# A change to a kernel

A Trainium2 kernel in Tile for eight cores. Each change is traced through the code before it is run; then its result is given, and at the end why.

## The inputs

From the reference program:

~~~python
kernel_name = 'mk_adaln_d1_jaxref_r8_597daf'
~~~

The reference program's inputs, by name, type and shape, before any split over the cores:

~~~text
L0_attn_x: bfloat16 [4, 512, 128]
L0_attn_emb_weight: bfloat16 [32, 16]
L0_attn_qkv_w: bfloat16 [3072, 128]
L0_attn_o_w: bfloat16 [128, 1024]
L0_ffn_router_w: bfloat16 [160, 128]
L0_ffn_expert_bias: bfloat16 [160]
L0_ffn_w_gate: bfloat16 [160, 64, 128]
L0_ffn_w_down: bfloat16 [160, 128, 64]
L0_ffn_w_gate_shared: bfloat16 [64, 128]
L0_ffn_w_down_shared: bfloat16 [128, 64]
L0_c: bfloat16 [4, 128]
L0_wmod: bfloat16 [128, 768]
~~~

## The kernel

This version passes the check below.

~~~python
import numpy as np
import ml_dtypes
from concourse import mybir
import concourse.bass as bass
BF = mybir.dt.bfloat16
F32 = mybir.dt.float32
I32 = mybir.dt.int32
AF = mybir.ActivationFunctionType
OP = mybir.AluOpType
AX = mybir.AxisListType
OKSUM = 128 * 32 + 16 * 512
LOWS = [0, 1, 2, 3, 4, 5, 6, 7, 8, 12, 16, 23, 32, 46, 64, 91]
def input_shard_spec():
    return {
        "L0_attn_x": (("core_a", "core_b"), None, None),
        "L0_c": (("core_a", "core_b"), None),
    }
def _bucket(rel):
    a = abs(rel)
    b = max(k for k in range(16) if LOWS[k] <= a)
    return b + (16 if rel > 0 else 0)
def _bias_select():
    d = np.zeros((2, 32, 512), np.float32)
    for half, s in ((0, 1), (1, -1)):
        far = 31 if s > 0 else 15
        for n in range(511):
            d[half, _bucket(s * (255 - n)), n] += 1.0
            d[half, far, n] -= 1.0
    return d
def kernel(tc, ins, outs):
    nc = tc.nc
    bf16 = ml_dtypes.bfloat16
    eye = np.eye(128, dtype=np.float32)
    c_sel = nc.inline_tensor(_bias_select().astype(bf16), name="c_sel")
    c_perm = nc.inline_tensor(np.stack([np.concatenate([eye[::-1], eye], 1), np.concatenate([eye, eye[::-1]], 1)]).astype(bf16), name="c_perm")
    c_eye = nc.inline_tensor(eye.astype(bf16), name="c_eye")
    c_selx = nc.inline_tensor(np.repeat(eye[0:32, 0:32], 64, axis=1).astype(bf16), name="c_selx")
    x = ins["L0_attn_x"]
    cv = ins["L0_c"]
    wmod = ins["L0_wmod"]
    qkv = ins["L0_attn_qkv_w"]
    o_w = ins["L0_attn_o_w"]
    emb = ins["L0_attn_emb_weight"]
    rw = ins["L0_ffn_router_w"]
    eb = ins["L0_ffn_expert_bias"]
    wg = ins["L0_ffn_w_gate"].rearrange("e i h -> (e i) h")
    wd = ins["L0_ffn_w_down"]
    wgs = ins["L0_ffn_w_gate_shared"]
    wds = ins["L0_ffn_w_down_shared"]
    b_dram = nc.dram_tensor("b_scr", [16, 512], F32)
    e_dram = nc.dram_tensor("e_scr", [16, 512], BF)
    c_dram = [nc.dram_tensor(f"c_scr{t}", [160, 128], BF) for t in range(2)]
    from contextlib import ExitStack
    ET = mybir.EngineType
    with ExitStack() as st:
        cst = st.enter_context(tc.sbuf_pool(name="cst", bufs=1))
        wrk = st.enter_context(tc.sbuf_pool(name="wrk", bufs=3))
        prg = st.enter_context(tc.sbuf_pool(name="prg", bufs=6))
        srg = st.enter_context(tc.sbuf_pool(name="srg", bufs=20))
        big = st.enter_context(tc.psum_pool(name="big", bufs=2))
        st.enter_context(tc.manual_schedule(engines={ET.PE, ET.Activation, ET.DVE, ET.Pool, ET.SP}))
        st_a = ExitStack()
        epl = st_a.enter_context(tc.sbuf_pool(name="epl", bufs=1))
        pp = st.enter_context(tc.psum_pool(name="pp", bufs=1))
        wup = cst.tile([128, 512], BF, name="wup")
        nc.vector.memset(wup[:], 0.0)
        pe_half = nc.tensor.snap(nc.tensor.partition_id() % 2)
        pe_t = [nc.tensor.snap(64 - 64 * pe_half), nc.tensor.snap(64 * pe_half)]
        xt = cst.tile([128, 4, 128], BF, name="xt")
        nc.sync.dma_start(out=xt[:], in_=x[0].rearrange("(a p) d -> p a d", p=128))
        cT = cst.tile([128, 1], BF, name="cT")
        nc.scalar.dma_start(out=cT[:], in_=cv.rearrange("o d -> d o"))
        nc.scalar.preload_act_table_set("natural_log_exp_and_others")
        sel = cst.tile([32, 2, 512], BF, name="sel")
        nc.gpsimd.dma_start(out=sel[:], in_=c_sel.rearrange("o p f -> p o f"))
        em = cst.tile([32, 16], BF, name="em")
        nc.gpsimd.dma_start(out=em[:], in_=emb[:, :])
        p_half = nc.gpsimd.snap(nc.gpsimd.partition_id() % 2)
        p_blk = [nc.gpsimd.snap(p_half * (3 - 2 * t) + t) for t in range(2)]
        perm = cst.tile([128, 256], BF, name="perm")
        nc.gpsimd.dma_start(out=perm[:], in_=c_perm[bass.ds(p_half, 1), :, :].rearrange("o p f -> p (o f)"))
        wm = cst.tile([128, 768], BF, name="wm")
        nc.sync.dma_start(out=wm[:], in_=wmod[:, :])
        wq = cst.tile([128, 3072], BF, name="wq")
        for j in range(3):
            nc.sync.dma_start_transpose(out=wq[:, 1024 * j:1024 * j + 1024].unsqueeze(1), in_=qkv[1024 * j:1024 * j + 1024, :])
        wgT = cst.tile([128, 10240], BF, name="wgT")
        wdT = cst.tile([128, 80, 128], BF, name="wdT")
        wdY = cst.tile([128, 80, 64], BF, name="wdY")
        owT = cst.tile([128, 8, 128], BF, name="owT")
        rwT = cst.tile([128, 160], BF, name="rwT")
        wgsT = cst.tile([128, 64], BF, name="wgsT")
        xres = cst.tile([128, 2, 128], BF, name="xres")
        def swap_a(eng, k0, k1):
            eng.tensor_copy(wdY[64:128, 8 * k0:8 * k1, :], wdT[0:64, 8 * k0:8 * k1, 64:128])
        def swap_b(eng, k):
            eng.tensor_copy(wdT[0:64, 8 * k:8 * k + 8, 64:128], wdT[64:128, 8 * k:8 * k + 8, 0:64])
            eng.tensor_copy(wdT[64:128, 8 * k:8 * k + 8, 0:64], wdY[64:128, 8 * k:8 * k + 8, :])
        def warm(pool, tag, n):
            wps = pool.tile([128, 512], F32, name="wps", tag=tag)
            for _ in range(n):
                nc.tensor.matmul(wps[:], lhsT=wup[:, 0:128], rhs=wup[:], start=True, stop=True)
        one_k = cst.tile([1, 128], BF, name="one_k")
        one_c = cst.tile([128, 1], F32, name="one_c")
        madd = cst.tile([128, 4], F32, name="madd")
        V = cst.tile([128, 4, 16, 65], BF, name="V")
        nc.vector.memset(one_k[:], 1.0)
        eps = cst.tile([128, 1], F32, name="eps")
        nc.vector.memset(eps[:], 1e-5)
        nhalf = cst.tile([128, 4], F32, name="nhalf")
        nc.vector.memset(nhalf[:], -0.5)
        nc.vector.memset(one_c[:], 1.0)
        nc.vector.memset(madd[:], 0.0)
        nc.vector.memset(madd[:, 1::2], 1.0)
        nc.vector.memset(V[:, :, :, 64:65], 1.0)
        cex = cst.tile([128, 1], F32, name="cex")
        crec = cst.tile([128, 1], F32, name="crec")
        sc32 = cst.tile([128, 1], F32, name="sc32")
        schl = cst.tile([128, 2], BF, name="schl")
        schl_b = cst.tile([128, 2, 128], BF, name="schl_b")
        modg = cst.tile([128, 2, 128], F32, name="modg")
        gsgn = cst.tile([128, 2, 128], F32, name="gsgn")
        gate = cst.tile([128, 2, 128], F32, name="gate")
        modc = cst.tile([128, 4], F32, name="modc")
        st1 = cst.tile([128, 4, 6], F32, name="st1")
        mv1 = cst.tile([128, 4, 2], F32, name="mv1")
        rs1 = cst.tile([128, 4], F32, name="rs1")
        xn = cst.tile([128, 4, 128], BF, name="xn")
        hT = cst.tile([128, 512], BF, name="hT")
        hTq = cst.tile([128, 256], BF, name="hTq")
        warm(big, "big", 3)
        e_ps = pp.tile([16, 512], F32, name="e_ps", tag="a")
        nc.tensor.matmul(e_ps[:], lhsT=em[:], rhs=sel[:, bass.ds(pe_half, 1), :].rearrange("p o f -> p (o f)"), start=True, stop=True)
        warm(big, "big", 1)
        e_sb = cst.tile([16, 512], BF, name="e_sb")
        nc.scalar.activation(cex[:], cT[:], AF.Exp, scale=-1.0)
        for a in range(4):
            nc.vector.bn_stats(st1[:, a, :], xt[:, a, :])
        for a in range(4):
            nc.vector.bn_aggr(mv1[:, a, :], st1[:, a, :])
        nc.vector.tensor_scalar(cex[:], cex[:], 1.0, None, OP.add)
        nc.vector.reciprocal(crec[:], cex[:])
        nc.vector.tensor_mul(sc32[:], cT[:], crec[:])
        nc.vector.tensor_copy(schl[:, 0:1], sc32[:])
        nc.vector.tensor_sub(schl[:, 1:2], sc32[:], schl[:, 0:1])
        nc.scalar.activation(rs1[:], mv1[:, :, 1], AF.Ln, bias=eps[:])
        nc.scalar.activation(rs1[:], rs1[:], AF.Exp, scale=-0.5)
        nc.scalar.activation(e_sb[:], e_ps[:], AF.Exp)
        nc.gpsimd.dma_start(out=e_dram[:, :], in_=e_sb[:])
        nc.gpsimd.tensor_scalar(schl_b[:], schl[:].unsqueeze(2).to_broadcast([128, 2, 128]), 2.0, None, OP.mult)
        modc_ps = pp.tile([128, 4], F32, name="modc_ps", tag="k")
        for n, j in enumerate((0, 1, 3, 4)):
            for z in range(2):
                nc.tensor.matmul(modc_ps[:, n:n + 1], lhsT=wm[:, 128 * j:128 * j + 128], rhs=schl[:, z:z + 1], start=(z == 0), stop=(z == 1))
        warm(big, "big", 1)
        wps = big.tile([128, 512], F32, name="wps", tag="big")
        nc.tensor.matmul(wps[:, 0:256], lhsT=wup[:, 0:128], rhs=wup[:, 0:256], start=True, stop=True)
        nmr = cst.tile([128, 1], F32, name="nmr")
        nc.vector.tensor_scalar(nmr[:], mv1[:, 3, 0:1], rs1[:, 3:4], -1.0, OP.mult, OP.mult)
        for a in range(3):
            nc.vector.tensor_scalar(xn[:, a, :], xt[:, a, :], mv1[:, a, 0:1], rs1[:, a:a + 1], OP.subtract, OP.mult)
        nc.scalar.activation(xn[:, 3, :], xt[:, 3, :], AF.Identity, scale=rs1[:, 3:4], bias=nmr[:])
        nc.vector.tensor_add(modc[:], modc_ps[:], madd[:])
        hq_ps = pp.tile([128, 256], F32, name="hq_ps", tag="q")
        h_ps = [pp.tile([128, 256], F32, name=f"h_ps{z}", tag="va"[z]) for z in range(2)]
        for a in range(4):
            xa = xn[:, bass.ds(pe_half * (3 - 2 * a) + a, 1), :].rearrange("p o d -> p (o d)")
            if a < 2:
                nc.tensor.matmul(hq_ps[:, 128 * a:128 * a + 128], lhsT=xa, rhs=perm[:, 128:256], start=True, stop=True)
            nc.tensor.matmul(h_ps[a // 2][:, 128 * (a % 2):128 * (a % 2) + 128], lhsT=xa, rhs=perm[:, 0:128], start=True, stop=True)
        warm(big, "big", 1)
        nc.scalar.activation(hTq[:], hq_ps[:], AF.Identity, scale=modc[:, 1:2], bias=modc[:, 0:1])
        for z in range(2):
            nc.vector.tensor_scalar(hT[:, 256 * z:256 * z + 256], h_ps[z][:], modc[:, 1:2], modc[:, 0:1], OP.mult, OP.add)
        idn = cst.tile([128, 128], BF, name="idn")
        nc.sync.dma_start(out=idn[:], in_=c_eye[:, :])
        idn32 = cst.tile([128, 128], F32, name="idn32")
        ebias = cst.tile([1, 160], BF, name="ebias")
        nc.sync.dma_start(out=ebias[:], in_=eb[:].unsqueeze(0))
        wds_n = cst.tile([128, 64], BF, name="wds_n")
        nc.sync.dma_start(out=wds_n[:], in_=wds[:, :])
        selx = cst.tile([32, 32, 64], BF, name="selx")
        nc.sync.dma_start(out=selx[:].rearrange("p e i -> p (e i)"), in_=c_selx[:, :])
        E = epl.tile([128, 16, 384], BF, name="E")
        base = e_dram[:, :]
        for g in range(4):
            src = bass.AP(base.tensor, 4 * g * 512, [[1, 128], [512, 4], [1, 384]])
            nc.sync.dma_start(out=E[:, 4 * g:4 * g + 4, :], in_=src)
        nc.sync.dma_start_transpose(out=owT[:], in_=o_w[:, :])
        nc.sync.dma_start_transpose(out=rwT[:].unsqueeze(1), in_=rw[:, :])
        nc.sync.dma_start_transpose(out=wgsT[:].unsqueeze(1), in_=wgs[:, :])
        nc.sync.dma_start_transpose(out=wgT[:].unsqueeze(1), in_=wg[:, :])
        wd_flat = wd[:, :, :]
        for k in (0, 40):
            nc.sync.dma_start_transpose(
                out=wdT[:, k:k + 40, :].rearrange("p k d -> p (k d)").unsqueeze(1),
                in_=bass.AP(wd_flat.tensor, 16384 * k, [[128, 5120], [1, 128]]))
        QT = cst.tile([128, 8, 256], BF, name="QT")
        KT = cst.tile([128, 8, 512], BF, name="KT")
        aT = cst.tile([128, 8, 2, 128], BF, name="aT")
        rec = cst.tile([128, 8, 2, 2, 1], F32, name="rec")
        Pt, Av, As, Tp, Sp = {}, {}, {}, {}, {}
        ORD = [(1, 0, 2, 3), (2, 1, 0, 3)]
        def evac(eng, out, in_):
            if eng is nc.scalar:
                nc.scalar.activation(out, in_, AF.Copy)
            else:
                eng.tensor_copy(out, in_)
        def proj_q(p, eng=nc.vector):
            q_ps = pp.tile([128, 256], F32, name="q_ps", tag="v" if p == 1 else "q")
            nc.tensor.matmul(q_ps[:], lhsT=wq[:, 128 * p:128 * p + 128], rhs=hTq[:], start=True, stop=True)
            evac(eng, QT[:, p, :], q_ps[:])
        def proj_k(p):
            k_ps = pp.tile([128, 512], F32, name="k_ps", tag="k")
            nc.tensor.matmul(k_ps[:], lhsT=wq[:, 1024 + 128 * p:1024 + 128 * p + 128], rhs=hT[:], start=True, stop=True)
            nc.vector.tensor_copy(KT[:, p, :], k_ps[:])
        def proj_v(a, g, eng, tag="v"):
            v_ps = pp.tile([128, 8, 64], F32, name="v_ps", tag=tag)
            nc.tensor.matmul(v_ps[:], lhsT=hT[:, 128 * a:128 * a + 128], rhs=wq[:, 2048 + 512 * g:2048 + 512 * g + 512], start=True, stop=True)
            pend.append((eng, V[:, a, 8 * g:8 * g + 8, 0:64], v_ps[:]))
        pend = []
        def evac_v():
            while pend:
                evac(*pend.pop(0))
        def scores(i, slots=range(4)):
            t, p = divmod(i, 8)
            if i not in Sp:
                Sp[i] = big.tile([128, 2, 4, 128], F32, name="s_ps", tag="big")
                Pt[i] = prg.tile([128, 2, 4, 128], BF, name="P", tag="p2")
            for s_ in slots:
                ka = ORD[t][s_]
                for h in range(2):
                    nc.tensor.matmul(
                        Sp[i][:, h, s_, :],
                        lhsT=KT[64 * h:64 * h + 64, p, 128 * ka:128 * ka + 128],
                        rhs=QT[64 * h:64 * h + 64, p, 128 * t:128 * t + 128], start=True, stop=True)
        def expo(i, a=0, b=4):
            nc.scalar.activation(Pt[i][:, :, a:b, :], Sp[i][:, :, a:b, :], AF.Exp, scale=0.125)
        def emul(i):
            t, p = divmod(i, 8)
            P = Pt[i]
            Eb = E[:, 2 * p:2 * p + 2, :].rearrange("p h (s q) -> p h s q", q=128)
            if i < 5:
                nc.gpsimd.tensor_mul(P[:, :, 0:2, :], P[:, :, 0:2, :], Eb[:, :, 0:2, :])
            elif t == 0:
                nc.gpsimd.tensor_mul(P[:, :, 0, :], P[:, :, 0, :], Eb[:, :, 0, :])
            else:
                nc.gpsimd.tensor_mul(P[:, :, 0, :], P[:, :, 0, :], Eb[:, :, 0, :])
        def emul_v(i):
            t, p = divmod(i, 8)
            P = Pt[i]
            Eb = E[:, 2 * p:2 * p + 2, :].rearrange("p h (s q) -> p h s q", q=128)
            b = 3 if t else 2
            nc.vector.tensor_mul(P[:, :, 1:b, :], P[:, :, 1:b, :], Eb[:, :, 1:b, :])
        def av_mm(i):
            t, p = divmod(i, 8)
            P = Pt[i]
            avb = pp.tile([128, 512], F32, name="av", tag="v" if i >= 5 and i % 2 else "a")
            av = avb[:, 0:130].rearrange("p (h d) -> p h d", h=2)
            Av[i] = av
            if i >= 5:
                nc.tensor.matmul(avb[:, 256:384], lhsT=wup[:, 0:128], rhs=wup[:, 0:128], start=True, stop=True)
            for h in range(2):
                for n, s_ in enumerate((3, 2, 1, 0)):
                    nc.tensor.matmul(av[:, h, :], lhsT=P[:, h, s_, :], rhs=V[:, ORD[t][s_], 2 * p + h, :], start=(n == 0), stop=(n == 3))
        def norm(i):
            t, p = divmod(i, 8)
            av = Av[i]
            nc.vector.reciprocal(rec[:, p, t], av[:, :, 64:65])
            As[i] = wrk.tile([128, 2, 64], BF, name="a_sb")
            nc.vector.tensor_mul(As[i][:], av[:, :, 0:64], rec[:, p, t].to_broadcast([128, 2, 64]))
        def transp_mm(i, a_sb):
            t_ps = pp.tile([128, 128], F32, name="t_ps", tag="q")
            nc.tensor.matmul(t_ps[:], lhsT=a_sb[:].rearrange("p h d -> p (h d)"), rhs=perm[:, 128:256], start=True, stop=True)
            Tp[i] = t_ps
        def transp_evac(i, eng):
            t, p = divmod(i, 8)
            evac(eng, aT[:, p, t, :], Tp[i][:])
        rw32 = cst.tile([128, 160], F32, name="rw32")
        wdsT = cst.tile([64, 128], BF, name="wdsT")
        spread = cst.tile([128, 2, 192], BF, name="spread")
        cntE = cst.tile([16, 1], F32, name="cntE")
        ejk = cst.tile([16, 512], BF, name="ejk")
        lok = cst.tile([128, 32], F32, name="lok")
        cnt = cst.tile([128, 1], F32, name="cnt")
        okf = cst.tile([1, 1], I32, name="okf")
        att, xps, lgp, cbp, acc, Su, Ct = {}, {}, {}, {}, {}, {}, {}
        def gates():
            modg_ps = pp.tile([128, 2, 128], F32, name="modg_ps", tag="a")
            for n, j in enumerate((2, 5)):
                for z in range(2):
                    nc.tensor.matmul(modg_ps[:, n, :], lhsT=schl_b[:, z, :], rhs=wm[:, 128 * j:128 * j + 128], start=(z == 0), stop=(z == 1))
            nc.scalar.activation(modg[:], modg_ps[:], AF.Copy)
        def gate_ops(k, z):
            if z == 0:
                nc.gpsimd.tensor_scalar(gsgn[:, k, :], modg[:, k, :], 0.0, -0.5, OP.is_ge, OP.add)
            if z == 1:
                nc.gpsimd.tensor_mul(gate[:, k, :], modg[:, k, :], gsgn[:, k, :])
            if z == 2:
                nc.gpsimd.tensor_scalar(gate[:, k, :], gate[:, k, :], 0.25, 2.0, OP.max, OP.mult)
            if z == 3:
                nc.gpsimd.tensor_mul(gate[:, k, :], gate[:, k, :], gsgn[:, k, :])
        def aside(i):
            if i in (1, 2, 3):
                gate_ops(0, i - 1)
            if i == 7:
                gate_ops(0, 3)
            if i == 10:
                nc.gpsimd.tensor_copy(rw32[:], rwT[:])
            if i in (5, 6):
                t = i - 5
                nc.gpsimd.tensor_copy(xres[:, t, :], xt[:, bass.ds(p_blk[t], 1), :].rearrange("p o d -> p (o d)"))
            if i == 8:
                nc.gpsimd.tensor_copy(idn32[:], idn[:])
            if i == 9:
                nc.gpsimd.memset(spread[:], 0.0)
                nc.gpsimd.tensor_copy(spread[:, :, 64:128], idn[:].rearrange("p (m r) -> p r m", r=2))
            if i == 8:
                ds_ps = pp.tile([64, 128], BF, name="ds_ps", tag="k")
                nc.tensor.transpose(ds_ps[:], wds_n[:], idn[:])
                nc.vector.tensor_copy(wdsT[:], ds_ps[:])
        x1 = cst.tile([128, 2, 128], F32, name="x1")
        st2 = cst.tile([128, 2, 6], F32, name="st2")
        mv2 = cst.tile([128, 2, 2], F32, name="mv2")
        rs2 = cst.tile([128, 2], F32, name="rs2")
        xn2 = cst.tile([128, 2, 128], F32, name="xn2")
        hhi = cst.tile([128, 2, 128], BF, name="hhi")
        hfu = cst.tile([128, 2, 128], F32, name="hfu")
        prb = cst.tile([128, 2, 160], F32, name="prb")
        prz = cst.tile([128, 2, 160], F32, name="prz")
        msk = prz
        mx8 = cst.tile([128, 2, 8], F32, name="mx8")
        sm = cst.tile([128, 2], F32, name="sm")
        rsm = cst.tile([128, 2], F32, name="rsm")
        cmb = cst.tile([128, 2, 160], BF, name="cmb")
        cbT = cst.tile([128, 2, 128], BF, name="cbT")
        cb0 = cst.tile([32, 2, 128], BF, name="cb0")
        ssh = cst.tile([64, 2, 128], BF, name="ssh")
        xsh = cst.tile([128, 2, 128], F32, name="xsh")
        xhl = cst.tile([128, 2, 2, 128], BF, name="xhl")
        NS = 16
        PICKED = (0,)
        def ptile(shape, dt, name):
            return pp.tile(shape, dt, name=name, tag="k")
        def oproj(t, ps):
            if t not in att:
                att[t] = pp.tile([128, 128], F32, name=f"att{t}", tag="ka"[t])
            for p in ps:
                nc.tensor.matmul(att[t][:], lhsT=aT[:, p, t, :], rhs=owT[:, p, :], start=(p == 0), stop=(p == 7))
        def x1_stage(t):
            nc.vector.tensor_mul(x1[:, t, :], att[t][:], gate[:, 0, :])
            nc.vector.tensor_add(x1[:, t, :], x1[:, t, :], xres[:, t, :])
            nc.vector.bn_stats(st2[:, t, :], x1[:, t, :])
            nc.vector.bn_aggr(mv2[:, t, :], st2[:, t, :])
        def rstd(t, eng):
            r = rs2[:, t:t + 1]
            if eng is nc.scalar:
                nc.scalar.activation(r, mv2[:, t, 1:2], AF.Ln, bias=eps[:])
                nc.scalar.activation(r, r, AF.Exp, scale=-0.5)
            else:
                nc.gpsimd.tensor_scalar(r, mv2[:, t, 1:2], 1e-5, None, OP.add)
                nc.gpsimd.tensor_tensor(r, r, nhalf[:, 0:1], OP.pow)
        def xn_stage(t):
            nc.vector.tensor_scalar(xn2[:, t, :], x1[:, t, :], mv2[:, t, 0:1], rs2[:, t:t + 1], OP.subtract, OP.mult)
        def x2_mm(t):
            xps[t] = ptile([128, 128], F32, f"x2_ps{t}")
            nc.tensor.transpose(xps[t][:], xn2[:, t, :], idn32[:])
        def x2_evac(t):
            nc.vector.tensor_scalar(hfu[:, t, :], xps[t][:], modc[:, 3:4], modc[:, 2:3], OP.mult, OP.add)
            nc.vector.tensor_copy(hhi[:, t, :], hfu[:, t, :])
        def lg_mm(t):
            lgp[t] = ptile([128, 160], F32, f"lg_ps{t}")
            nc.tensor.matmul(lgp[t][:], lhsT=one_k[:], rhs=ebias[:], start=True, stop=False)
            nc.tensor.matmul(lgp[t][:], lhsT=hfu[:, t, :], rhs=rw32[:], start=False, stop=True)
        def lg_post(t):
            nc.vector.max(mx8[:, t, :], lgp[t][:])
            nc.vector.match_replace(prz[:, t, :], mx8[:, t, :], lgp[t][:], -3.0e38)
        def mask(t):
            nc.vector.tensor_scalar(msk[:, t, :], prz[:, t, :], -2.9e38, None, OP.is_le)
        def probs(t):
            nc.scalar.activation(prb[:, t, :], lgp[t][:], AF.Tanh, scale=0.5)
        def cmb_vec(t):
            nc.vector.scalar_tensor_tensor(cmb[:, t, :], prb[:, t, :], 1.0, msk[:, t, :], OP.add, OP.mult, accum_out=sm[:, t:t + 1])
        def cmb_mm(t):
            cbp[t] = ptile([128, 2, 128], BF, f"cb_ps{t}")
            nc.tensor.transpose(cbp[t][:, 0, :], cmb[:, t, 2 * NS:160], idn[:])
            nc.tensor.transpose(cbp[t][0:32, 1, :], cmb[:, t, 0:2 * NS], idn[:])
        def cb_evac(t, eng=nc.sync):
            nc.vector.tensor_copy(cb0[:, t, :], cbp[t][0:32, 1, :])
            eng.dma_start(out=bass.AP(c_dram[t][:, :].tensor, 128 * 128, [[128, 16], [2048, 2], [1, 128]]), in_=cb0[:, t, :])
            nc.vector.tensor_copy(cbT[:, t, :], cbp[t][:, 0, :])
            eng.dma_start(out=bass.AP(c_dram[t][:, :].tensor, 0, [[128, 64], [8192, 2], [1, 128]]), in_=cbT[:, t, :])
        def fetch(t, c, eng=nc.sync):
            C = crg.tile([128, 16, 128], BF, name="C", tag="c4")
            Ct[t, c] = C
            for par in range(2):
                off = par * 8192 + (c - 1) * 2048 if c else 16384 + par * 2048
                src = bass.AP(c_dram[t][:, :].tensor, off, [[0, 64], [128, 16], [1, 128]])
                (nc.sync if par else eng).dma_start(out=C[64 * par:64 * par + 64, :, :], in_=src)
        Ups = {}
        def silu(t, g):
            nc.scalar.activation(Su[t, g][:], Ups[t, g][:], AF.Silu)
        def up(t, g, act=True):
            Su[t, g] = srg.tile([128, 8, 128], BF, name="S", tag="s2")
            u_ps = big.tile([128, 8, 128], F32, name="u_ps", tag="big")
            Ups[t, g] = u_ps
            for j in range(8):
                p = 8 * g + j
                nc.tensor.matmul(u_ps[:, j, :], lhsT=wgT[:, 128 * p:128 * p + 128], rhs=hhi[:, t, :], start=True, stop=True)
            if act:
                silu(t, g)
        csp = {}
        def pick(t, g):
            for z in range(2):
                cs_ps = pp.tile([128, 4, 128], F32, name="cs_ps", tag="qv"[z])
                csp[t, g, z] = cs_ps
                for j in range(4):
                    p = 8 * g + 4 * z + j
                    nc.tensor.matmul(cs_ps[:, j, :], lhsT=selx[:, 2 * p:2 * p + 2, :], rhs=cb0[:, t, :], start=True, stop=True)
        def weigh(t, g, zs=range(2)):
            S = Su[t, g]
            if t == 0 and g in PICKED:
                if (t, g, 0) not in csp:
                    pick(t, g)
                for z in zs:
                    cs_ps = csp[t, g, z]
                    nc.vector.tensor_mul(S[:, 4 * z:4 * z + 4, :], S[:, 4 * z:4 * z + 4, :], cs_ps[:])
            else:
                o = 8 * (g % 2)
                nc.vector.tensor_mul(S[:], S[:], Ct[t, g // 2][:, o:o + 8, :])
        def down(t, g):
            if g == 0:
                acc[t] = pp.tile([128, 128], F32, name=f"acc{t}", tag="ak"[t])
            for j in range(8):
                p = 8 * g + j
                nc.tensor.matmul(acc[t][:], lhsT=Su[t, g][:, j, :], rhs=wdT[:, p, :], start=(p == 0), stop=(p == 79))
        sps = {}
        def shared_up():
            sh_ps = ptile([64, 2, 128], F32, "sh_ps")
            nc.tensor.matmul(sh_ps[:], lhsT=wgsT[:], rhs=hhi[:], start=True, stop=True)
            nc.scalar.activation(ssh[:], sh_ps[:], AF.Silu)
        def shared_down():
            sps[0] = ptile([128, 2, 128], F32, "os_ps")
            for t in range(2):
                nc.tensor.matmul(sps[0][:, t, :], lhsT=ssh[:, t, :], rhs=wdsT[:], start=True, stop=True)
        def shared_add():
            nc.vector.tensor_mul(xsh[:], sps[0][:], gate[:, 1:2, :].to_broadcast([128, 2, 128]))
            nc.gpsimd.tensor_add(xsh[:], xsh[:], x1[:])
            nc.gpsimd.tensor_copy(xhl[:, 0, :, :], xsh[:])
            nc.gpsimd.tensor_sub(xhl[:, 1, :, :], xsh[:], xhl[:, 0, :, :])
            nc.vector.tensor_scalar(rsm[:], sm[:], 2e-9, 0.4, OP.add, OP.mult)
            nc.vector.reciprocal(rsm[:], rsm[:])
        def finish(t):
            yv, av, gv = yn[:, t, :], acc[t][:], gate[:, 1, :]
            yv, gv = [w.rearrange("p (d r) -> p d r", r=2) for w in (yv, gv)]
            nc.vector.scalar_tensor_tensor(yv, av.rearrange("p (r d) -> p d r", r=2), rsm[:, t:t + 1], gv, OP.mult, OP.mult)
        zps = {}
        def place(par, src, start, stop):
            for t in range(2):
                nc.tensor.matmul(zps[par][:], lhsT=spread[:, par, bass.ds(pe_t[t], 128)], rhs=src[:, t, :], start=start and t == 0, stop=stop and t == 1)
        def residual():
            for par in range(2):
                zps[par] = pp.tile([128, 128], F32, name="z_ps", tag="qv"[par])
                place(par, xhl[:, 0, :, :], True, False)
                place(par, xhl[:, 1, :, :], False, False)
        def interleave(yout):
            for par in range(2):
                place(par, yn, False, True)
                evac((nc.vector, nc.scalar)[par], yout[:, par, :], zps[par][:])
        def range_check(k):
            if k == 0:
                nc.vector.tensor_scalar(ejk[:], e_sb[:], 1e-10, None, OP.is_ge)
                nc.vector.scalar_tensor_tensor(ejk[:], e_sb[:], 1e10, ejk[:], OP.is_le, OP.mult, accum_out=cntE[:])
                recf = rec[:].rearrange("p a b c o -> p (a b c o)")
                nc.vector.tensor_scalar(lok[:], recf, 1e-30, None, OP.is_ge)
                nc.vector.scalar_tensor_tensor(lok[:], recf, 1e20, lok[:], OP.is_le, OP.mult, accum_out=cnt[:])
            else:
                ok_ps = ptile([1, 1], F32, "ok_ps")
                nc.tensor.matmul(ok_ps[:], lhsT=cnt[:], rhs=one_c[:], start=True, stop=False)
                nc.tensor.matmul(ok_ps[:], lhsT=cntE[:], rhs=one_c[0:16, :], start=False, stop=True)
                nc.vector.tensor_copy(okf[:], ok_ps[:])
        proj_q(0, nc.scalar)
        for z in range(2):
            k_ps = pp.tile([128, 256], F32, name="k_ps", tag="ka"[z])
            nc.tensor.matmul(k_ps[:], lhsT=wq[:, 1024:1152], rhs=hT[:, 256 * z:256 * z + 256], start=True, stop=True)
            nc.vector.tensor_copy(KT[:, 0, 256 * z:256 * z + 256], k_ps[:])
        proj_q(1)
        scores(0)
        expo(0)
        proj_k(1)
        proj_v(0, 0, nc.scalar, "a")
        proj_v(1, 0, nc.scalar)
        evac_v()
        emul(0)
        for i in range(16):
            if i > 0:
                expo(i)
            evac_v()
            if 4 <= i:
                transp_evac(i - 4, nc.vector if i < 12 else nc.scalar)
            if i < 6:
                proj_k(i + 2)
                proj_q(i + 2)
            if i + 1 < 16:
                scores(i + 1)
            if i >= 6:
                emul_v(i - 1)
            if i == 13:
                rstd(0, nc.scalar)
                xn_stage(0)
            if i == 14:
                lg_mm(0)
            if i == 11:
                oproj(0, range(8))
                x1_stage(0)
            if i == 0:
                gates()
            if i >= 2:
                av_mm(i - 2)
                if i == 13:
                    x2_mm(0)
                    x2_evac(0)
                if i == 14:
                    lg_post(0)
                    mask(0)
                if i == 15:
                    up(0, 0, False)
                norm(i - 2)
            if i >= 3:
                transp_mm(i - 3, As[i - 3])
            if i < 6:
                proj_v((2, 3, 0, 1, 2, 3)[i], (0, 0, 1, 1, 1, 1)[i], nc.vector if i == 0 else nc.scalar)
            if i > 0:
                emul(i)
            aside(i)
        A, B = 0, 1
        nc.scalar.preload_act_table_set("silu_and_others")
        probs(0)
        silu(A, 0)
        up(A, 1)
        cmb_vec(0)
        transp_evac(12, nc.vector)
        av_mm(14)
        emul_v(15)
        norm(14)
        cmb_mm(0)
        transp_mm(13, As[13])
        for z in range(4):
            gate_ops(1, z)
        cb_evac(0)
        transp_evac(13, nc.vector)
        up(A, 2)
        av_mm(15)
        norm(15)
        transp_mm(14, As[14])
        transp_evac(14, nc.vector)
        for k in range(2):
            swap_a(nc.gpsimd, k, k + 1)
            swap_b(nc.gpsimd, k)
        up(A, 3)
        transp_mm(15, As[15])
        transp_evac(15, nc.vector)
        oproj(1, range(7))
        range_check(0)
        up(A, 4)
        oproj(1, [7])
        x1_stage(1)
        st_a.close()
        crg = st.enter_context(tc.sbuf_pool(name="crg", bufs=8, reuse_waits="tile"))
        y = cst.tile([128, 2, 128], BF, name="y")
        yn = cst.tile([128, 2, 128], BF, name="yn")
        y2 = cst.tile([128, 2, 128], BF, name="y2")
        for c in range(5):
            fetch(A, c)
        rstd(1, nc.gpsimd)
        swap_a(nc.vector, 2, 5)
        for k in range(2, 5):
            swap_b(nc.gpsimd, k)
        up(A, 5)
        weigh(A, 0, [0])
        range_check(1)
        xn_stage(1)
        weigh(A, 0, [1])
        up(A, 6)
        up(A, 7)
        x2_mm(1)
        x2_evac(1)
        down(A, 0)
        lg_mm(1)
        probs(1)
        lg_post(1)
        up(A, 8)
        mask(1)
        cmb_vec(1)
        up(A, 9)
        cmb_mm(1)
        cb_evac(1)
        swap_a(nc.vector, 5, 10)
        for c in range(5):
            fetch(B, c)
        for k in range(5, 10):
            swap_b(nc.gpsimd, k)
        ops = {"u": up, "w": weigh, "d": down, "p": pick}
        seq = ("wA1 uB0 s0 wA2 wA3 uB1 dA1 s1 dA2 wA4 uB2 dA3 s2 wA5 uB3 dA4 wA6 uB4 dA5 wA7 uB5 dA6 uB6 dA7 wA8 uB7 wA9 uB8 dA8 wB0 uB9 dB0 wB1 dA9 dB1 "
               "wB2 wB3 dB2 wB4 dB3 wB5 dB4 wB6 dB5 wB7 dB6 wB8 dB7 wB9 r dB8 f0 dB9 f1")
        for w in seq.split():
            if w[0] in ops:
                ops[w[0]]("AB".index(w[1]), int(w[2]))
            elif w == "r":
                residual()
            elif w[0] == "s":
                (shared_up, shared_down, shared_add)[int(w[1])]()
            else:
                finish(int(w[1]))
        interleave(y)
        okv = nc.values_load(okf[0:1, 0:1], min_val=0, max_val=16384)
        with tc.If(okv < OKSUM):
            eb_ps = ptile([16, 512], F32, "eb_ps")
            nc.tensor.matmul(eb_ps[:], lhsT=em[:], rhs=sel[:, bass.ds(pe_half, 1), :].rearrange("p o f -> p (o f)"), start=True, stop=True)
            eb_sb = prg.tile([16, 512], F32, name="eb_sb", tag="p2")
            nc.vector.tensor_copy(eb_sb[:, 0:512], eb_ps[:])
            nc.sync.dma_start(out=b_dram[:, :], in_=eb_sb[:, 0:512])
            bbase = b_dram[:, :]
            for p in range(8):
                a_sb = [wrk.tile([128, 2, 64], BF, name="a_sb") for _ in range(2)]
                for h in range(2):
                    B = prg.tile([128, 512], F32, name="B", tag="p2")
                    nc.sync.dma_start(out=B[:, 0:384], in_=bass.AP(bbase.tensor, (2 * p + h) * 512, [[1, 128], [1, 384]]))
                    for qt in range(2):
                        f_ps = pp.tile([128, 512], F32, name="f_ps", tag="v")
                        nc.tensor.matmul(f_ps[:], lhsT=QT[64 * h:64 * h + 64, p, 128 * qt:128 * qt + 128], rhs=KT[64 * h:64 * h + 64, p, :], start=True, stop=True)
                        sf = prg.tile([128, 512], F32, name="sf", tag="p2")
                        nc.vector.tensor_scalar(sf[:, 0:512], f_ps[:], 0.125, None, OP.mult)
                        for a in range(2 + qt):
                            o = 128 * (1 - a + qt)
                            nc.vector.tensor_add(sf[:, 128 * a:128 * a + 128], sf[:, 128 * a:128 * a + 128], B[:, o:o + 128])
                        mxr = wrk.tile([128, 1], F32, name="mxr")
                        nc.vector.reduce_max(mxr[:], sf[:, 0:512], axis=AX.X)
                        nc.vector.tensor_scalar(mxr[:], mxr[:], -1.0, None, OP.mult)
                        lsum = wrk.tile([128, 1], F32, name="lsum")
                        pf = prg.tile([128, 1024], BF, name="pf", tag="p2")
                        nc.scalar.activation(pf[:, 0:512], sf[:, 0:512], AF.Exp, bias=mxr[:], accum_out=lsum[:])
                        nc.vector.reciprocal(lsum[:], lsum[:])
                        tp_ps = ptile([128, 512], BF, "tp_ps")
                        for a in range(4):
                            nc.tensor.transpose(tp_ps[:, 128 * a:128 * a + 128], pf[:, 128 * a:128 * a + 128], idn[:])
                        nc.vector.tensor_copy(pf[:, 512:1024], tp_ps[:])
                        fo_ps = pp.tile([128, 64], F32, name="fo_ps", tag="a")
                        for a in range(4):
                            nc.tensor.matmul(fo_ps[:], lhsT=pf[:, 512 + 128 * a:640 + 128 * a], rhs=V[:, a, 2 * p + h, 0:64], start=(a == 0), stop=(a == 3))
                        nc.vector.tensor_scalar(a_sb[qt][:, h, :], fo_ps[:], lsum[:], None, OP.mult)
                for qt in range(2):
                    transp_mm(8 * qt + p, a_sb[qt])
                    transp_evac(8 * qt + p, nc.vector)
            att.clear()
            for t in range(2):
                oproj(t, range(8))
                x1_stage(t)
                rstd(t, nc.gpsimd)
                xn_stage(t)
                x2_mm(t)
                x2_evac(t)
                lg_mm(t)
                lg_post(t)
                mask(t)
                probs(t)
                cmb_vec(t)
                cmb_mm(t)
                cb_evac(t)
            shared_up()
            shared_down()
            shared_add()
            for t in range(2):
                for g in range(10):
                    if g % 2 == 0:
                        fetch(t, g // 2)
                    csp.clear()
                    up(t, g)
                    weigh(t, g)
                    down(t, g)
            residual()
            for t in range(2):
                finish(t)
            interleave(y2)
            nc.gpsimd.tensor_copy(y[:], y2[:])
        every = cst.tile([128, 8, 256], BF, name="every")
        half = [every[64 * t:64 * t + 64] for t in range(2)]
        with tc.collective(replica_groups=[list(range(8))], shared_outs=[every[:]], sems=2) as cc:
            for t in range(2):
                cc.remote_dma_broadcast_einops(half[t], y[64 * t:64 * t + 64].rearrange("p t d -> p (t d)"), remote_sem=cc.sems[t], repeat="R p f -> S p R f")
            for t in range(2):
                cc.wait_inc(cc.sems[t], 16, acquire=[half[t]])
        for t in range(2):
            dst = bass.AP(outs[0][:, :, :].tensor, 128 * 128 * t, [[256, 64], [256 * 128, 8], [1, 256]])
            nc.sync.dma_start(out=dst, in_=every[64 * t:64 * t + 64, :, :])
~~~

## The check

Each version is built for the chip and then run in the instruction-level simulator with its race detector on. The run must end, and the outputs must be finite and agree with the reference within bounds. A version can fail by a data race, a semaphore race, a deadlock, NaN or inf, wrong values, a read of memory that it has not written, or a refusal by the build. The simulator fills memory that was never written with NaN and refuses most reads of bytes that still belong to an earlier tile. Tile gives a tile its slot at its first write; tiles of one tag take their slots in the order in which the code first writes them, while other ready work may be reordered; a deadlock over slots is found when the kernel is built.

## Change 1, to the kernel above

~~~diff
--- before.py
+++ after.py
@@ -276,7 +276,7 @@
         def transp_evac(i, eng):
             t, p = divmod(i, 8)
             evac(eng, aT[:, p, t, :], Tp[i][:])
-        rw32 = cst.tile([128, 160], F32, name="rw32")
+        hlo = cst.tile([128, 2, 128], BF, name="hlo")
         wdsT = cst.tile([64, 128], BF, name="wdsT")
         spread = cst.tile([128, 2, 192], BF, name="spread")
         cntE = cst.tile([16, 1], F32, name="cntE")
@@ -305,8 +305,6 @@
                 gate_ops(0, i - 1)
             if i == 7:
                 gate_ops(0, 3)
-            if i == 10:
-                nc.gpsimd.tensor_copy(rw32[:], rwT[:])
             if i in (5, 6):
                 t = i - 5
                 nc.gpsimd.tensor_copy(xres[:, t, :], xt[:, bass.ds(p_blk[t], 1), :].rearrange("p o d -> p (o d)"))
@@ -337,7 +335,7 @@
         cb0 = cst.tile([32, 2, 128], BF, name="cb0")
         ssh = cst.tile([64, 2, 128], BF, name="ssh")
         xsh = cst.tile([128, 2, 128], F32, name="xsh")
-        xhl = cst.tile([128, 2, 2, 128], BF, name="xhl")
+        xhl = cst.tile([128, 2, 128], BF, name="xhl")
         NS = 16
         PICKED = (0,)
         def ptile(shape, dt, name):
@@ -368,10 +366,12 @@
         def x2_evac(t):
             nc.vector.tensor_scalar(hfu[:, t, :], xps[t][:], modc[:, 3:4], modc[:, 2:3], OP.mult, OP.add)
             nc.vector.tensor_copy(hhi[:, t, :], hfu[:, t, :])
+            (nc.vector if t else nc.gpsimd).tensor_sub(hlo[:, t, :], hfu[:, t, :], hhi[:, t, :])
         def lg_mm(t):
             lgp[t] = ptile([128, 160], F32, f"lg_ps{t}")
             nc.tensor.matmul(lgp[t][:], lhsT=one_k[:], rhs=ebias[:], start=True, stop=False)
-            nc.tensor.matmul(lgp[t][:], lhsT=hfu[:, t, :], rhs=rw32[:], start=False, stop=True)
+            nc.tensor.matmul(lgp[t][:], lhsT=hhi[:, t, :], rhs=rwT[:], start=False, stop=False)
+            nc.tensor.matmul(lgp[t][:], lhsT=hlo[:, t, :], rhs=rwT[:], start=False, stop=True)
         def lg_post(t):
             nc.vector.max(mx8[:, t, :], lgp[t][:])
             nc.vector.match_replace(prz[:, t, :], mx8[:, t, :], lgp[t][:], -3.0e38)
@@ -428,10 +428,10 @@
             else:
                 o = 8 * (g % 2)
                 nc.vector.tensor_mul(S[:], S[:], Ct[t, g // 2][:, o:o + 8, :])
-        def down(t, g):
-            if g == 0:
+        def down(t, g, js=range(8)):
+            if g == 0 and js[0] == 0:
                 acc[t] = pp.tile([128, 128], F32, name=f"acc{t}", tag="ak"[t])
-            for j in range(8):
+            for j in js:
                 p = 8 * g + j
                 nc.tensor.matmul(acc[t][:], lhsT=Su[t, g][:, j, :], rhs=wdT[:, p, :], start=(p == 0), stop=(p == 79))
         sps = {}
@@ -445,9 +445,7 @@
                 nc.tensor.matmul(sps[0][:, t, :], lhsT=ssh[:, t, :], rhs=wdsT[:], start=True, stop=True)
         def shared_add():
             nc.vector.tensor_mul(xsh[:], sps[0][:], gate[:, 1:2, :].to_broadcast([128, 2, 128]))
-            nc.gpsimd.tensor_add(xsh[:], xsh[:], x1[:])
-            nc.gpsimd.tensor_copy(xhl[:, 0, :, :], xsh[:])
-            nc.gpsimd.tensor_sub(xhl[:, 1, :, :], xsh[:], xhl[:, 0, :, :])
+            nc.gpsimd.tensor_add(xhl[:], xsh[:], x1[:])
             nc.vector.tensor_scalar(rsm[:], sm[:], 2e-9, 0.4, OP.add, OP.mult)
             nc.vector.reciprocal(rsm[:], rsm[:])
         def finish(t):
@@ -455,17 +453,17 @@
             yv, gv = [w.rearrange("p (d r) -> p d r", r=2) for w in (yv, gv)]
             nc.vector.scalar_tensor_tensor(yv, av.rearrange("p (r d) -> p d r", r=2), rsm[:, t:t + 1], gv, OP.mult, OP.mult)
         zps = {}
-        def place(par, src, start, stop):
-            for t in range(2):
-                nc.tensor.matmul(zps[par][:], lhsT=spread[:, par, bass.ds(pe_t[t], 128)], rhs=src[:, t, :], start=start and t == 0, stop=stop and t == 1)
+        def place(par, src, t, start, stop):
+            nc.tensor.matmul(zps[par][:], lhsT=spread[:, par, bass.ds(pe_t[t], 128)], rhs=src[:, t, :], start=start, stop=stop)
         def residual():
             for par in range(2):
                 zps[par] = pp.tile([128, 128], F32, name="z_ps", tag="qv"[par])
-                place(par, xhl[:, 0, :, :], True, False)
-                place(par, xhl[:, 1, :, :], False, False)
+                for t in range(2):
+                    place(par, xhl, t, t == 0, False)
+                place(par, yn, 0, False, False)
         def interleave(yout):
             for par in range(2):
-                place(par, yn, False, True)
+                place(par, yn, 1, False, True)
                 evac((nc.vector, nc.scalar)[par], yout[:, par, :], zps[par][:])
         def range_check(k):
             if k == 0:
@@ -573,7 +571,6 @@
         for c in range(5):
             fetch(A, c)
         rstd(1, nc.gpsimd)
-        swap_a(nc.vector, 2, 5)
         for k in range(2, 5):
             swap_b(nc.gpsimd, k)
         up(A, 5)
@@ -583,16 +580,21 @@
         weigh(A, 0, [1])
         up(A, 6)
         up(A, 7)
+        down(A, 0, range(4))
         x2_mm(1)
         x2_evac(1)
-        down(A, 0)
+        down(A, 0, range(4, 8))
         lg_mm(1)
+        swap_a(nc.vector, 2, 5)
+        weigh(A, 1)
         probs(1)
         lg_post(1)
         up(A, 8)
         mask(1)
         cmb_vec(1)
         up(A, 9)
+        down(A, 1)
+        weigh(A, 2)
         cmb_mm(1)
         cb_evac(1)
         swap_a(nc.vector, 5, 10)
@@ -601,8 +603,8 @@
         for k in range(5, 10):
             swap_b(nc.gpsimd, k)
         ops = {"u": up, "w": weigh, "d": down, "p": pick}
-        seq = ("wA1 uB0 s0 wA2 wA3 uB1 dA1 s1 dA2 wA4 uB2 dA3 s2 wA5 uB3 dA4 wA6 uB4 dA5 wA7 uB5 dA6 uB6 dA7 wA8 uB7 wA9 uB8 dA8 wB0 uB9 dB0 wB1 dA9 dB1 "
-               "wB2 wB3 dB2 wB4 dB3 wB5 dB4 wB6 dB5 wB7 dB6 wB8 dB7 wB9 r dB8 f0 dB9 f1")
+        seq = ("uB0 s0 wA3 dA2 uB1 s1 wA4 dA3 uB2 wA5 s2 dA4 uB3 wA6 dA5 uB4 wA7 dA6 uB5 wA8 dA7 uB6 wA9 dA8 uB7 wB0 dA9 uB8 wB1 f0 uB9 dB0 wB2 dB1 "
+               "wB3 dB2 wB4 dB3 wB5 dB4 wB6 dB5 wB7 dB6 wB8 dB7 r wB9 dB8 dB9 f1")
         for w in seq.split():
             if w[0] in ops:
                 ops[w[0]]("AB".index(w[1]), int(w[2]))
@@ -678,9 +680,9 @@
                     up(t, g)
                     weigh(t, g)
                     down(t, g)
+            finish(0)
             residual()
-            for t in range(2):
-                finish(t)
+            finish(1)
             interleave(y2)
             nc.gpsimd.tensor_copy(y[:], y2[:])
         every = cst.tile([128, 8, 256], BF, name="every")
~~~

### Trace

1. The hunks in order.
   - `rw32` gives way to `hlo` [128,2,128] BF, and the i == 10 copy into `rw32` goes.
   - `xhl` loses its hi/lo axis.
   - `x2_evac` gains a `tensor_sub` into `hlo`, on Pool for t=0 and on DVE for t=1. `lg_mm` becomes bias plus two bf16 matmuls.
   - `down` takes `js`.
   - `shared_add` writes `xhl` directly.
   - `place` takes one `t`, and `residual` also places `yn` row 0.
   - `swap_a(nc.vector, 2, 5)` moves from before the `swap_b` loop for k = 2..4 to after `lg_mm(1)`.
   - `down(A, 0)` is split, and `weigh(A,1)`, `down(A,1)`, `weigh(A,2)` move ahead of `seq`.
   - `seq` is reordered, and the fallback calls `finish(0)`, `residual()`, `finish(1)`.

2. Logits. Does anything still read `rw32`? Its only reader was the second matmul of `lg_mm`, now replaced. `hlo[:, t, :]` is written in `x2_evac(t)` from `hfu` and `hhi`, both written just above it by DVE. All three are SBUF, so Pool may run the t=0 form. `x2_evac(0)` runs at i=13 and `lg_mm(0)` at i=14. For t=1, `x2_evac(1)` precedes `lg_mm(1)`. In `lg_ps` the flags run True, False, False, with the last stop True, in one bank of tag k. The hi/lo pair keeps about 16 bits of `hfu`, and `rw32` held only bf16 values, so the logits barely move.

3. Could the new Pool `tensor_sub` at i=13 tie a knot? It waits for DVE's `hhi`, which waits for PE's `x2_mm(0)`, issued after `av_mm(11)`. Pool's `emul(13)` comes later and is needed only by `av_mm(13)` at i=15. The graph runs forward.

4. `down` with `range(4)`: `js[0] == 0` creates `acc[0]` on tag a. `range(4, 8)` has `js[0]` = 4 and reuses it. p runs 0..3, then 4..7, and start is set only at p=0. Between the halves PE transposes into `x2_ps` on tag k, another bank. The prior tile of tag a, `att[1]`, was read by `x1_stage(1)` earlier. `acc[0]`'s accumulation survives.

5. Residual. `xhl` is written by Pool from `xsh` and `x1` in s2, before r. `rsm` is also computed in s2, and f0 comes later in `seq`, after dA9. So `yn[:, 0, :]` exists when r places it. `yn[:, 1, :]` is written at f1 and read in `interleave`. The `z_ps` groups sit on q and v: start at t=0 of `xhl`, stop in `interleave`. The cs_ps tiles on q and v were read in `weigh(A, 0)`. One rounding of the residual to bf16 is added, comparable to the rounding of bf16 `y`.

6. Slots. srg has 20 buffers for 20 `up` tiles. crg has 8 for ten fetches: `fetch(B,3)` reuses `Ct[0,0]`, read by wA1, now earlier. `fetch(B,4)` reuses `Ct[0,1]`, last read by wA3 in `seq`. SP waits there on DVE, and DVE's wA3 needs A's fetched data, queued before B's. `acc[1]` on tag k is first written at dB0, after s2 has read `os_ps`. No cycle appears here.

7. The moved swap. The roles are:
   `eng.tensor_copy(wdY[64:128, 8 * k0:8 * k1, :], wdT[0:64, 8 * k0:8 * k1, 64:128])` saves the upper right quarter of each block.
   `eng.tensor_copy(wdT[0:64, 8 * k:8 * k + 8, 64:128], wdT[64:128, 8 * k:8 * k + 8, 0:64])` overwrites that quarter, and
   `eng.tensor_copy(wdT[64:128, 8 * k:8 * k + 8, 0:64], wdY[64:128, 8 * k:8 * k + 8, :])` reads the saved copy.
   So `swap_a` must precede `swap_b` for each k.

8. By hand per k. For k=0 and 1, `swap_a(nc.gpsimd, k, k + 1)` stands directly before `swap_b(nc.gpsimd, k)`, so `wdY` blocks 0..15 are written first. For k=5..9, `swap_a(nc.vector, 5, 10)` still precedes the loop, so blocks 40..79 are saved. For k=2..4 the code now reads `rstd(1, nc.gpsimd)`, then `swap_b(nc.gpsimd, k)` for k=2,3,4. Only after `up(A,5)`, `weigh(A,0,...)`, `up(A,7)`, `x2_evac(1)` and `lg_mm(1)` comes `swap_a(nc.vector, 2, 5)`.

9. Does any other line write `wdY[64:128, 16:40, :]` before then? `wdY` appears only in its allocation and in the two swap helpers. There is no memset and no DMA into it. Its pool is `cst` with one buffer, opened first, so no earlier tile lies there. Those 24 blocks are therefore never written when `swap_b(2)` reads `wdY[64:128, 16:24, :]`.

10. Could dependency tracking rescue the order? Tile orders by program order of accesses: the later `swap_a` becomes a write after the read of `wdY`, and a read after the write of `wdT`. The edges make DVE wait for Pool, fixing the wrong order on every schedule. It is neither a race nor a cycle.

11. What follows: Pool copies the NaN fill into `wdT[64:128, 16:40, 0:64]`, and `down` of g=2, 3 and 4 for both t contracts over all 128 partitions. The original upper right quarter is also lost. If the read itself is let through, NaN reaches `acc` and then `y`.

12. Forecast. The logit split, the `js` split, the residual and the slots close. The certain fault is `swap_b` for k=2 reading 8 blocks of `wdY` that nothing has written, with k=3 and 4 alike. Its first form is a read of never-written memory; the same bytes would otherwise surface as NaN in `acc`.

Verdict before the run: it reads memory that it has not written, or goes out of bounds (chance of passing: 3 in 100).

### Result

The version read memory that it had not written, or went out of bounds.

~~~text
concourse.bass_interp.WorkerFailure: Worker process crashed during simulation: 1 (exit code 1), 2 (exit code 1), 3 (exit code 1), 4 (exit code 1), 5 (exit code 1), 6 (exit code 1), 7 (exit code 1), 8 (exit code 1)
Worker 1 raised RuntimeError: Attempt to read data for sbuf tensor wdY_142 (id: 16) accessed memory that's uninitialized
(The other workers' errors are in this exception's `raised`, and on stderr.)
~~~

## Trying a fix

Steps 8 and 9 found this fault. The unwritten tensor in worker 1's message, `wdY_142`, is `wdY`, read by `swap_b` before `swap_a(nc.vector, 2, 5)` saves blocks 16 to 39. Moving the `swap_b` loop behind the save keeps the later DVE copy.

~~~diff
--- before.py
+++ after.py
@@ -572,6 +572,4 @@
             fetch(A, c)
         rstd(1, nc.gpsimd)
-        for k in range(2, 5):
-            swap_b(nc.gpsimd, k)
         up(A, 5)
         weigh(A, 0, [0])
@@ -587,4 +585,6 @@
         lg_mm(1)
         swap_a(nc.vector, 2, 5)
+        for k in range(2, 5):
+            swap_b(nc.gpsimd, k)
         weigh(A, 1)
         probs(1)
~~~

Each `swap_b` now follows the `swap_a` that saves its blocks, and `dA2`, the first use of blocks 16 to 39, still comes later in `seq`. Before it `down` reads only blocks 0 to 15. Pool waits for one DVE copy that depends on nothing from Pool's moved loop, so no cycle appears, and no tile is added. The remaining risk is numeric: the single bf16 residual and the split logits have not yet been compared with the reference. Chance of passing: 88 in 100.

The patched version passed the check.

The run confirms that the reordered helpers pass together with the split logits, the bf16 residual and the new `seq`, none of which was tested alone; the patched version was not run on a chip. The patch cures the fault. It gives up the early place of Pool's loop, ahead of `up(A, 5)` to `lg_mm(1)`. Putting `swap_a(nc.vector, 2, 5)` back before the old loop would by the code also mend it (not run), but takes back that line of the change.

## Why change 1 failed

The rule comes from the code: a quarter must be saved in `wdY` before `swap_b` overwrites it and reads the copy back. Before the change, `swap_a(nc.vector, 2, 5)` stood before the loop, and Tile's dependencies, which follow program order, made Pool wait for DVE's save.

On a chip the result would be wrong too (not run): the original quarter is lost, and stale `wdY` bytes reach `down` for groups 2 to 4 of both `t`.

The trace in hindsight. The forecast was right, with the right cause. Steps 7 to 9 decided it, and they hold. The message settles the doubt in steps 11 and 12 between a refused read and NaN in `acc`: the read itself was refused. The pass of the patched version, which keeps the changes to logits, `js`, residual and `seq`, agrees with steps 2 to 6 in the simulator only.

To carry over. When a change moves one of a pair of helpers that save and then overwrite a region, list for each index which call writes the scratch tile before the first call that reads it.
